# A change to a kernel

A Trainium2 kernel in raw Bass for eight cores. Each change is traced through the code before it is run; then its result is given, and at the end why.

## The inputs

From the reference program:

~~~python
kernel_name = 'mk_adaln_d2_jaxref_r8_2eeb36'
~~~

The reference program's inputs, by name, type and shape, before any split over the cores:

~~~text
L0_attn_x: float32 [16, 512, 128]
L0_attn_Wq: float32 [128, 512]
L0_attn_Wk: float32 [128, 512]
L0_attn_Wv: float32 [128, 512]
L0_attn_Wout: float32 [512, 128]
L0_attn_bout: float32 [128]
L0_ffn_w_gate: float32 [128, 8]
L0_ffn_w_expert: float32 [128, 128]
L0_ffn_b_expert: float32 [128]
L0_c: float32 [16, 128]
L0_wmod: float32 [128, 768]
L1_attn_Wq: float32 [128, 128]
L1_attn_Wk: float32 [128, 128]
L1_attn_Wv: float32 [128, 128]
L1_attn_bias_table: float32 [255, 16]
L1_attn_ln_gamma: float32 [128]
L1_attn_ln_beta: float32 [128]
L1_ffn_w_router: float32 [128, 8]
L1_ffn_w_gating: float32 [128, 8]
L1_ffn_w_gate: float32 [8, 128, 512]
L1_ffn_w_up: float32 [8, 128, 512]
L1_ffn_w_down: float32 [8, 512, 128]
L1_c: float32 [16, 128]
L1_wmod: float32 [128, 768]
~~~

## The kernel

This version passes the check below. Parts that the changes do not touch are left out, as marked.

~~~python
import numpy as np
import concourse.bass as bass
from concourse import mybir
from concourse.alu_op_type import AluOpType as ALU
from contextlib import ExitStack
F32 = mybir.dt.float32
F32R = mybir.dt.float32r
I32 = mybir.dt.int32
ACT = mybir.ActivationFunctionType
X = mybir.AxisListType.X
CORES = 8
BATCHES, S, D = 16, 512, 128
OWN = BATCHES // CORES
BEFORE = BATCHES - OWN
EARLY = 2
B = BEFORE + OWN
P = 128
NC = S // P
EPS = 1e-5
H0, DH0 = 8, 64
PAIRS = H0 // 2
HALVES = PAIRS // 2
# ... lines 23 to 26 left out
G, HG = 4, 4
QR = HG * DH1
SCALE1 = D ** -0.5
TAB = 255
E1, FF = 8, 512
FC = FF // P
TEMP = 0.1
NH = 3
# ... lines 35 to 40 stand in the diff
    def add(k, *s):
        steps.append((k, s))
    def ahead(k, p):
        if p + 1 < PAIRS:
            return [(k, ("max0", p + 1, i)) for i in range(4)], (k, ("mt0", p + 1))
        if k < last:
            return [(k + 1, ("max0", 0, i)) for i in range(4)], (k + 1, ("mt0", 0))
        return [(first, ("max1", 0, i)) for i in range(8)], (first, ("mt1", 0))
    def project(k, p):
        k, p = k + (p + 2) // PAIRS, (p + 2) % PAIRS
        add(*((k, "proj0", p) if k <= last else (first, "proj1", p)))
    def after0(k, at):
        between = {(1, 0): [("out0",), ("ln", 1)], (1, 1): [("lnb", 1)], (1, 2): [("ht", 1)], (1, 3): [("gate0",)],
                   (2, 0): [("pos",)]}
        for s in between.get(at, ()):
            add(k, *s)
    def before1(k, at):
# ... lines 58 to 74 stand in the diff
            steps.append(mixture.pop(0))
            if mixture[0][1][0] == "down":
                steps.append(mixture.pop(0))
    for s in (("load",), ("init", 0), ("ln", 0), ("lnb", 0), ("init", 1), ("ht", 0), ("scb",),
              ("proj0", 0), ("v0", 0), ("v0", 1), ("gates",), ("xp",)):
# ... lines 80 to 82 left out
    add(0, "proj0", 1)
    add(0, "init", 2)
    add(0, "mt0", 0)
    for k in range(total):
        for p in range(PAIRS):
            maxima, turned = ahead(k, p)
            prev = (k, p - 1) if p else (k - 1, PAIRS - 1)
            n = len(maxima) // 4
            def beside(spot):
                if k:
# ... lines 93 to 129 stand in the diff
            beside("d")
            project(k, p)
            beside("e")
    groups = [(k, g) for k in range(first, total) for g in range(G)]
    for n, (k, g) in enumerate(groups):
        prev, nxt = groups[n - 1] if n else None, groups[n + 1] if n + 1 < len(groups) else None
        for jc in range(NC):
# ... lines 137 to 152 stand in the diff
                    after0(last, (2, jc))
                if hp == 1:
                    if n == 0 and jc in (1, 2):
                        add(last, ("zt", "rz0")[jc - 1], HALVES - 1)
                    if n == 1:
                        after0(last, (1, jc))
                    if n == 2:
                        before1(last, (2, jc))
# ... lines 161 to 169 stand in the diff
                        add(first, *(("lnb", 4), ("ht", 3), ("route",))[jc])
                        if jc == 2:
# ... lines 172 to 182 stand in the diff
    steps += mixture[:-2] + [then[0], rest[0], then[1], rest[1]] + then[2:]
    return steps
def mixture_steps(k):
    steps = []
    for n in range(NF + 2):
        if n < NF:
            steps.append((k, ("gu", n)))
        if n >= 2:
            steps.append((k, ("down", n - 2)))
# ... lines 192 to 199 left out
        self.path, self.k, self.col = path, k, path.cols[k]
        self.prefix, self.first, self.last = path.prefix(k), k == path.counted, k == len(path.cols) - 1
# ... lines 202 to 204 left out
        self.cols, self.counted, self.last = cols, len(cols) - OWN, len(cols) - 1
        self.steps = path_steps(len(cols))
        self.batches = [Batch(self, k) for k in range(len(cols))]
        self.slot, self.before, last, n = {}, {}, [None] * (NU + 1), 0
# ... lines 209 to 221 left out
    def __init__(self, sem, per, early, base=0):
        self.sem, self.per, self.early, self.base = sem, per, early, base
    def at(self, path, batch, n=0):
        assert -self.per <= n < self.per
        if n < 0:
            batch, n = batch - 1, n + self.per
        if batch < 0:
            return self.base
        has = self.early if path.prefix(batch) else self.per
        before = sum(self.early if path.prefix(k) else self.per for k in range(batch))
        return self.base + before + min(n + 1, has)
class Chain:
    def __init__(self, sem):
        self.sem, self.n = sem, 0
    def add(self):
        self.n += 1
        return 1
def build_program(nc, x, cT, wmod, wqkv0, wout0, bout0, wg0, we0, be0, wqk1, wv1T, table, t_last,
                  gamma, beta, wr1, wgu1, wd1, counted, out):
    ctx = ExitStack()
    with ctx:
        def sb(name, shape, dt=F32):
            return ctx.enter_context(nc.sbuf_tensor(name, shape, dt))
        def sem(name):
            return ctx.enter_context(nc.semaphore(name))
# ... lines 247 to 267 left out
        neghalf = sb("neghalf", [P, NC])
        sT = sb("sT", [P, 2, B])
        modc = sb("modc", [P, 8, B])
        gam = sb("gam", [P, D])
# ... lines 272 to 285 stand in the diff
        xres = sb("xres", [P, 2, NC, D])
        qk = sb("qk", [P, 2, 2, 2, S], F32R)
        mrow = sb("mrow", [P, 2, S], F32R)
        onesr = sb("onesr", [P, P], F32R)
        xs = sb("xs", [P, 2, S], F32R)
        V = sb("V", [P, NC, H0 * DH0])
        Pt = sb("Pt", [P, NC, 2, S])
        PS = sb("PS", [P, 2, 2, S])
        zrow = sb("zrow", [P, S])
# ... lines 295 to 297 left out
        rzs = sb("rzs", [P, 2, S // QR])
# ... lines 299 to 322 left out
        zt = acc[:, :, :].rearrange("p c d -> p (c d)")
        scb = hs[:, 2, 0:2 * P].rearrange("p (l m) -> p l m", l=2)
# ... lines 325 to 341 left out
        O = ctx.enter_context(nc.psum_tensor("O", [P, S], F32))
        side = ctx.enter_context(nc.psum_tensor("Y", [P, 1, S], F32))
        ring.append(side)
        Y = side[:, 0, :].rearrange("p (c d) -> p c d", c=NC)
# ... lines 346 to 405 left out
        ot1_up = signal("ot1_up", 2 * G, 0)
# ... lines 407 to 410 left out
        ve_up = {n: signal(f"ve_up{n}", 1, int(n < 2)) for n in range(5)}
        nrm_up = {n: signal(f"nrm_up{n}", 1, int(n < 2)) for n in range(5)}
# ... lines 413 to 432 left out
        acc_up = signal("acc_up", E1, 0)
# ... lines 434 to 438 left out
        dve_a = Chain(sem("vector_a"))
        scb_up = signal("scb_up", 1, 1)
        xp_up = signal("xp_up", 1, 1)
        rstd_up = {n: signal(f"rstd_up{n}", 1, int(n < 2)) for n in range(5)}
# ... lines 443 to 450 left out
        pool_a = Chain(sem("pool_a"))
# ... lines 452 to 500 left out
        def run(eng, parts, chains=()):
            def walk(path, steps):
                for k, step in steps:
                    if step[0] in parts:
                        parts[step[0]](path.batches[k], *step[1:])
            walk(SHORT, SHORT.steps[:JOINED])
            counts = [c.n for c in chains]
            eng.wait_ge(flag_up.sem, flag_up.at(SHORT, EARLY - 1))
            with eng.If(eng.value_load(flag[0:1, 0:1], min_val=0, max_val=1) < 1):
                walk(SHORT, SHORT.steps[JOINED:])
            with eng.Else():
                for c, n in zip(chains, counts):
                    c.n = n
                walk(LONG, LONG.steps[JOINED:])
# ... lines 515 to 521 stand in the diff
            if n == NF - 2:
                return [] if ph.last else [(ph.path.batches[ph.k + 1], 0)]
            return [(ph, n + 2)] if n % 2 == 0 and (n or not ph.first) else []
        w0_parts = [slice(H0 * DH0 * q, H0 * DH0 * (q + 1)) for q in range(3)]
        def as32(ap):
            return ap.bitcast(F32)
        def normed(ph, n):
            return xin[:, :, :] if n == 0 else att[:, :, :] if n == 3 else xres[:, ph.par, :, :]
        block = ctx.enter_context(nc.Block())
        @block.sync
        def _(sp):
# ... lines 533 to 543 left out
            def init(ph, n):
                if n == 2:
                    sp.dma_start(raw1, wqk1).then_inc(s_w1, 16)
                    sp.wait_ge(s_tab, 1)
                    sp.dma_start(rawt[:, P:P + TAB], table).then_inc(s_tabx, 16)
                    for dst, src in ((wo[:, :, :], wout0.rearrange("(a p) d -> p a d", p=P)),
# ... lines 550 to 554 left out
                        sp.dma_start(dst, src).then_inc(s_small, 16)
# ... lines 556 to 564 left out
            def load(ph):
                if ph.k == 0:
                    return
                sp.wait_ge(nrm_up[0].sem, nrm_up[0].at(ph.path, ph.k - 1))
# ... lines 569 to 579 left out
        def _(pool):
# ... lines 581 to 595 left out
            pool.memset(neghalf[:, :], -0.5).then_inc(s_gconst, 1)
# ... lines 597 to 601 left out
            def scb_step(ph):
# ... lines 603 to 605 left out
                pool.tensor_copy(scb, sT[:, :, ph.col:ph.col + 1].broadcast_to([P, 2, P])).then_inc(scb_up.sem, 1)
            def xp(ph):
# ... lines 608 to 611 left out
                    pool.wait_ge(s_bo, 16)
                pool.tensor_tensor(gbo, gates[:, ph.par, 0, :], bo[:, :], ALU.mult).then_inc(pool_a.sem, pool_a.add())
                pool.wait_ge(pool_a.sem, pool_a.n)
                pool.tensor_tensor(xres[:, ph.par, :, :], xin[:, :, :], gbo.unsqueeze(1).broadcast_to([P, NC, D]),
# ... lines 616 to 627 stand in the diff
                ps = PS[:, p % 2, :, :]
                if jc == 1:
                    pool.wait_ge(z0_ps.sem, z0_ps.at(ph.path, t, p // 2 - 1))
                    pool.tensor_tensor(ps, Pt[:, 0, :, :], Pt[:, 1, :, :], ALU.add).then_inc(ps0_up.sem, 1)
# ... lines 632 to 634 left out
            def gate0(ph):
                if ph.first:
                    pool.wait_ge(s_small, 160)
                pool.tensor_tensor(gbe, gates[:, ph.par, 1, :], be[:, :], ALU.mult).then_inc(pool_a.sem, pool_a.add())
                pool.wait_ge(pool_a.sem, pool_a.n)
# ... lines 640 to 642 left out
            def v1(ph):
                t, last = ph.k, ph.path.last
                if ph.first:
                    pool.wait_ge(pv0_ps.sem, pv0_ps.at(ph.path, last, NC * PAIRS - 1))
                    pool.memset(V1[:, :, :, DH1:DH1 + 1], 1.0).then_inc(s_ones, 1)
                    pool.wait_ge(z0_ps.sem, z0_ps.at(ph.path, last, HALVES - 1))
# ... lines 649 to 651 left out
                pool.tensor_tensor(vt.rearrange("p c (h m) -> p c h m", h=H1), V1[:, :, :, 0:DH1],
                                   tlast[:, :].unsqueeze(1).unsqueeze(3).broadcast_to([P, NC, H1, DH1]),
                                   ALU.mult).then_inc(vt_up.sem, 1)
            def tv_step(ph):
                t, gate = ph.k, gates[:, ph.par, 2, :]
                pool.tensor_tensor(gbeta, gate, bet[:, :], ALU.mult).then_inc(pool_a.sem, pool_a.add())
                pool.wait_ge(pool_a.sem, pool_a.n)
                pool.tensor_tensor(gate, gate, gam[:, :], ALU.mult).then_inc(g1_up.sem, 1)
                pool.wait_ge(nrm_up[2].sem, nrm_up[2].at(ph.path, t))
# ... lines 661 to 663 left out
            def proj1(ph, g):
# ... lines 665 to 667 left out
                for h in range(HG):
                    pool.tensor_scalar(K1[g % 2][:, h, :], as32(ks[:, :]), mask[:, h:h + 1], 1.0,
                                       ALU.mult, ALU.mult).then_inc(km_up.sem, 1)
            def post1(ph):
# ... lines 672 to 682 left out
        def _(act):
            ID, EXP, TANH, COPY = ACT.Identity, ACT.Exp, ACT.Tanh, ACT.Copy
            act.wait_ge(s_c, 16)
            act.activation(cth, craw, TANH, scale=0.5).then_inc(s_th, 1)
            def init(ph, n):
# ... lines 688 to 694 left out
            def ht(ph, l):
# ... lines 696 to 700 left out
                if l != 1:
                    to = hT if l < 3 else fTs[1 - ph.first]
                    act.activation(to[:, 0, :], u[:, 0, :], ID, bias=b, scale=c).then_inc(hhi_up[l].sem, 1)
                act.activation(h32[:, :], u[:, 0, :], ID, bias=b, scale=c).then_inc(h32_up[l].sem, 1)
            def lnb(ph, n):
# ... lines 706 to 713 stand in the diff
                act.activation(V[:, 2 * i:2 * i + 2, :], unit(ph, "v0", i)[:, :, :], COPY).then_inc(v0_up.sem, 1)
            def proj0(ph, p):
                act.wait_ge(proj0_ps.sem, proj0_ps.at(ph.path, ph.k, p))
                act.activation(qk[:, p % 2, 0, :, :], unit(ph, "proj0", p)[:, :, :], COPY).then_inc(hi0_up.sem, 1)
            def mt0(ph, p):
                act.wait_ge(mt0_ps.sem, mt0_ps.at(ph.path, ph.k, p))
                act.activation(mrow[:, p % 2, :], unit(ph, "mt0", p)[:, 0, :], COPY).then_inc(m0_up.sem, 1)
            def sc0(ph, p, jc):
# ... lines 722 to 727 left out
                act.activation(Pt[:, jc, :, :], unit(ph, "sc0", p, jc)[:, :, :], EXP,
                               scale=SCALE0).then_inc(p0_up.sem, 1)
            def pv0(ph, p, jc):
# ... lines 731 to 736 left out
                act.activation(pairs_out[q % len(pairs_out)], O[:, :], COPY).then_inc(oc0_up.sem, 1)
            def z0(ph, m):
                act.wait_ge(z0_ps.sem, z0_ps.at(ph.path, ph.k, m))
                act.wait_ge(rz_up.sem, rz_up.at(ph.path, ph.k, m - 1))
                act.activation(zrow[:, :], unit(ph, "z0", m)[:, 0, :], COPY).then_inc(zc_up.sem, 1)
            def zt_step(ph, m):
                act.wait_ge(rz_up.sem, rz_up.at(ph.path, ph.k, m))
                act.wait_ge(rzt_up.sem, rzt_up.at(ph.path, ph.k, m - 1))
                act.activation(rzb[:, :, :].rearrange("p a (b c) -> p (a b) c", c=QR),
                               rzs[:, :, :].rearrange("p a b -> p (a b)").unsqueeze(2)
                               .broadcast_to([P, 2 * S // QR, QR]), COPY).then_inc(rzb_up.sem, 1)
            def gate0(ph):
                act.wait_ge(d0_up.sem, d0_up.at(ph.path, ph.k))
                act.activation(sm2[:, :, 0, :], sm[:, :, 0, :], EXP).then_inc(e0_up.sem, 1)
            def v1(ph):
                act.wait_ge(v1_ps.sem, v1_ps.at(ph.path, ph.k))
                if ph.first:
                    act.wait_ge(pv0_ps.sem, pv0_ps.at(ph.path, ph.path.last, NC * PAIRS - 1))
# ... lines 755 to 761 left out
            def tv_step(ph):
                act.wait_ge(tv_ps.sem, tv_ps.at(ph.path, ph.k))
                act.activation(tv[1 - ph.first], unit(ph, "tv")[:, 0, 0:D], COPY).then_inc(tv_up.sem, 1)
# ... lines 765 to 771 left out
            def mt1(ph, g):
                act.wait_ge(mt1_ps.sem, mt1_ps.at(ph.path, ph.k, g))
                act.activation(X1[g % 2][96:100, :], unit(ph, "mt1", g)[0:4, 0, :], COPY).then_inc(m1_up.sem, 1)
            def sc1(ph, g, jc, hp):
# ... lines 776 to 779 left out
                else:
                    act.wait_ge(pv0_ps.sem, pv0_ps.at(ph.path, ph.path.last, NC * (PAIRS - 1) + n))
                    act.wait_ge(ps0_up.sem, ps0_up.at(ph.path, ph.path.last, 3 * PAIRS - 1))
                act.activation(Pt[:, n % 4, :, :], unit(ph, "sc1", g, jc, hp)[:, :, :], EXP,
                               scale=SCALE1).then_inc(p1_up.sem, 1)
            def d1(ph, g):
# ... lines 786 to 789 left out
                act.activation(OT[g % 2][:, 0:S], O[:, :], COPY).then_inc(ot1_up.sem, 1)
                act.wait_ge(d1_ps.sem, d1_ps.at(ph.path, t, g))
                act.activation(OT[g % 2][:, S:S + 2 * P], unit(ph, "d1", g)[:, 0, 2 * P - 1::-1], COPY).then_inc(ot1_up.sem, 1)
            def weights(ph, m):
                if m == 0:
                    act.wait_ge(s_ffn, 32 * E1)
                hi_parts(ph, m)
            def route(ph):
                act.wait_ge(rt_up.sem, rt_up.at(ph.path, ph.k))
                act.activation(sm2[:, :, 0, :], sm[:, :, 0, :], EXP).then_inc(er_up.sem, 1)
                act.activation(sm2[:, :, 1, :], sm[:, :, 1, :], EXP, scale=1.0 / TEMP).then_inc(er_up.sem, 1)
            def gu(ph, n):
# ... lines 802 to 808 left out
                act.activation(th[:, n % 2, :], unit(ph, "gu", n)[:, 0, :], TANH, scale=0.5).then_inc(th_up.sem, 1)
                for b, m in pieces(ph, n):
                    hi_parts(b, m)
            def hi_parts(ph, m):
                f = ph.k
                e, q, i = m // 4, (m // 2) % 2, (m // 2) % 2
                if m >= 4 or not ph.first:
                    act.wait_ge(gu_ps.sem, gu_ps.at(ph.path, f, m - 3))
# ... lines 817 to 823 stand in the diff
        def _(dve):
            dve.memset(ones[:, :], 1.0).then_inc(s_const, 1)
            dve.memset(as32(xs[96:128, :, :]), 0.0).then_inc(s_rows, 1)
            def init(ph, n):
                if n == 0:
                    dve.wait_ge(s_th, 1)
                    dve.scalar_tensor_tensor(cth, cth, 1.0, craw, ALU.add, ALU.mult).then_inc(s_silu, 1)
                    dve.wait_ge(s_silu, 1)
                    dve.tensor_scalar(sT[:, :, :], cth, 0.5, None, ALU.mult).then_inc(s_silu, 1)
# ... lines 833 to 835 left out
                if n == 1:
# ... lines 837 to 840 left out
                    for done, q in enumerate(w0_parts, 1):
                        dve.wait_ge(s_whi, done)
                        dve.tensor_tensor(w0[:, 1, q], raw0[:, q], as32(w0[:, 0, q]), ALU.subtract).then_inc(s_w0, 1)
# ... lines 844 to 858 left out
            def gates_step(ph):
                t, n = ph.k, 1 if ph.prefix else 4
                dve.wait_ge(gates_ps.sem, gates_ps.at(ph.path, t))
                gp = unit(ph, "gates")[:, 0, 0:n * D].rearrange("p (k d) -> p k d", k=n)
                g, hv = gates[:, ph.par, 0:n, :], half[:, 0:n, :]
                dve.tensor_scalar(hv, gp, 0.0, 0.5, ALU.is_ge, ALU.subtract).then_inc(A.sem, A.add())
                dve.wait_ge(A.sem, A.n)
                dve.scalar_tensor_tensor(g, hv, 4.0, gp, ALU.mult, ALU.mult).then_inc(A.sem, A.add())
                dve.wait_ge(A.sem, A.n)
                dve.scalar_tensor_tensor(g, g, 0.5, hv, ALU.max, ALU.mult).then_inc(gates_up.sem, 1)
            def ln(ph, n):
                if n == 0:
# ... lines 871 to 895 stand in the diff
                to = hT if l < 3 else fTs[1 - ph.first]
                dve.wait_ge(h32_up[l].sem, h32_up[l].at(ph.path, ph.k))
                dve.tensor_tensor(to[:, 1, :], h32[:, :], as32(to[:, 0, :]), ALU.subtract).then_inc(hlo_up[l].sem, 1)
            def proj0(ph, p):
                i = p % 2
                dve.wait_ge(hi0_up.sem, hi0_up.at(ph.path, ph.k, p))
                dve.tensor_tensor(qk[:, i, 1, :, :], unit(ph, "proj0", p)[:, :, :], as32(qk[:, i, 0, :, :]),
                                  ALU.subtract).then_inc(lo0_up.sem, 1)
# ... lines 904 to 908 left out
            def zt_step(ph, m):
                t = ph.k
                dve.wait_ge(zc_up.sem, zc_up.at(ph.path, t, m))
# ... lines 912 to 921 stand in the diff
                dve.wait_ge(rzb_up.sem, rzb_up.at(ph.path, t, m))
                dve.transpose(rz0.rearrange("p a n -> p (a n)"), rzb[:, :, :].rearrange("p a n -> p (a n)")
                              ).then_inc(rzt_up.sem, 1)
                dve.wait_ge(rzt_up.sem, rzt_up.at(ph.path, t, m))
                for a in range(2):
# ... lines 927 to 929 left out
                    dve.tensor_tensor(o, o, rz0[:, a, :], ALU.mult).then_inc(o0_up.sem, 1)
            def wide(g):
                return g.unsqueeze(1).broadcast_to([P, NC, D])
            def out0(ph):
# ... lines 934 to 937 left out
                dve.tensor_tensor(nrm[:, :, :], y, wide(gates[:, ph.par, 0, :]), ALU.mult).then_inc(ga0_up.sem, 1)
                dve.wait_ge(ga0_up.sem, ga0_up.at(ph.path, t))
                dve.wait_ge(xp_up.sem, xp_up.at(ph.path, t))
                dve.tensor_tensor(xr, xr, nrm[:, :, :], ALU.add).then_inc(A.sem, A.add())
# ... lines 942 to 944 left out
            def gate0(ph):
# ... lines 946 to 956 left out
                dve.tensor_tensor(nrm[:, :, :], y, wide(gates[:, ph.par, 1, :]), ALU.mult).then_inc(y0_up.sem, 1)
# ... lines 958 to 960 left out
                dve.reciprocal(sc4[:, 3, :], sc4[:, 2, :]).then_inc(A.sem, A.add())
            def choose(lg, t):
                dve.tensor_reduce(sc4[:, 0, :], lg, X, ALU.max).then_inc(A.sem, A.add())
                dve.wait_ge(A.sem, A.n)
                dve.tensor_tensor(sm[:, :, 0, :], lg, w8(sc4[:, 0, :]), ALU.subtract).then_inc(d0_up.sem, 1)
                dve.wait_ge(d0_up.sem, d0_up.at(*t))
                dve.scalar_tensor_tensor(sm3[:, :, :], sm[:, :, 0, :], 0.0,
                                         rev[:, :].unsqueeze(1).broadcast_to([P, NC, E0]),
                                         ALU.is_equal, ALU.mult).then_inc(A.sem, A.add())
# ... lines 970 to 974 left out
            def count(ph):
# ... lines 976 to 983 left out
                dve.scalar_tensor_tensor(cs[:, 0, :], cs[:, 1, :], valid[:, ph.col:ph.col + 1], cs[:, 0, :],
                                         ALU.mult, ALU.add).then_inc(counts_up.sem, 1)
            def full(ph):
                dve.wait_ge(full_ps.sem, full_ps.at(ph.path, ph.k))
                dve.tensor_reduce(sc4[:, 0, 0:1], unit(ph, "full")[:, 0, 0:E0], X, ALU.min).then_inc(A.sem, A.add())
                dve.wait_ge(A.sem, A.n)
                dve.scalar_tensor_tensor(flag[:, :], sc4[:, 0, 0:1], float(CAP), valid[:, EARLY:EARLY + 1],
                                         ALU.is_lt, ALU.mult).then_inc(flag_up.sem, 1)
            def pos(ph):
# ... lines 993 to 1001 left out
                dve.tensor_tensor(sc4[:, 5, :], sc4[:, 4, :], sc4[:, 3, :], ALU.mult).then_inc(A.sem, A.add())
# ... lines 1003 to 1018 left out
            def max1(ph, g, k):
# ... lines 1020 to 1022 left out
                dve.tensor_reduce(nm1[:, g % 2, 2 * half:2 * half + 2, h], unit(ph, "max1", g, k)[:, :, :], X,
                                  ALU.max, negate=True).then_inc(max1_up.sem, 1)
            def nat(ph, g):
# ... lines 1026 to 1031 left out
                dve.reciprocal(rz1[:, :, :], o[:, :, :, DH1]).then_inc(A.sem, A.add())
                dve.wait_ge(A.sem, A.n)
                dve.tensor_tensor(a, o[:, :, :, 0:DH1],
                                  rz1[:, :, :].unsqueeze(3).broadcast_to([P, NC, HG, DH1]), ALU.mult).then_inc(A.sem, A.add())
                dve.wait_ge(A.sem, A.n)
                dve.tensor_tensor(a[:, 0:2], a[:, 0:2], d[:, :, :, 0:DH1], ALU.add).then_inc(att_up.sem, 1)
            def post1(ph):
                dve.wait_ge(tv_up.sem, tv_up.at(ph.path, ph.k))
                dve.wait_ge(att_up.sem, att_up.at(ph.path, ph.k, G - 1))
# ... lines 1041 to 1049 stand in the diff
                                  ).then_inc(A.sem, A.add())
                dve.wait_ge(A.sem, A.n)
                dve.wait_ge(xb_up.sem, xb_up.at(ph.path, t))
                dve.tensor_tensor(xr, nrm[:, :, :], xr, ALU.add).then_inc(xf_up.sem, 1)
                dve.wait_ge(xf_up.sem, xf_up.at(ph.path, t))
            def route(ph):
# ... lines 1056 to 1061 left out
                dve.tensor_tensor(d, lg, sc4[:, 0:2, :].rearrange("p a c -> p (a c)").unsqueeze(2)
                                  .broadcast_to([P, 2 * NC, E1]), ALU.subtract).then_inc(rt_up.sem, 1)
# ... lines 1064 to 1066 left out
                dve.tensor_tensor(sm3[:, :, :], sm2[:, :, 0, :], sm2[:, :, 1, :], ALU.mult).then_inc(A.sem, A.add())
                dve.wait_ge(A.sem, A.n)
                dve.reciprocal(s2, s2).then_inc(A.sem, A.add())
                dve.wait_ge(A.sem, A.n)
                s2v = s2.rearrange("p (c k) -> p c k", k=2)
                dve.tensor_tensor(sc4[:, 4, :], s2v[:, :, 0], s2v[:, :, 1], ALU.mult).then_inc(A.sem, A.add())
                dve.wait_ge(A.sem, A.n)
                dve.tensor_tensor(sm3[:, :, :], sm3[:, :, :], w8(sc4[:, 4, :]), ALU.mult).then_inc(A.sem, A.add())
# ... lines 1075 to 1079 left out
                dve.reciprocal(sc4[:, 6, :], sc4[:, 5, :]).then_inc(A.sem, A.add())
                dve.wait_ge(A.sem, A.n)
                dve.tensor_tensor(cw[:, ph.par, :, :], sm3[:, :, :], w8(sc4[:, 6, :]), ALU.mult).then_inc(cw_up.sem, 1)
            def lo_parts(ph, m):
# ... lines 1084 to 1086 left out
                dve.tensor_tensor(ws[:, i, 1, :, :], wgu[:, e, :, q * 256:(q + 1) * 256],
                                   as32(ws[:, i, 0, :, :]), ALU.subtract).then_inc(ws_up.sem, 1)
            def gu(ph, n):
                f = ph.k
                dve.wait_ge(th_up.sem, th_up.at(ph.path, f, n))
                dve.scalar_tensor_tensor(th[:, n % 2, :], th[:, n % 2, :], 1.0, unit(ph, "gu", n)[:, 0, :],
                                         ALU.add, ALU.mult).then_inc(gs_up.sem, 1)
                for b, m in pieces(ph, n):
                    lo_parts(b, m)
            def down(ph, n):
# ... lines 1097 to 1101 left out
                if e == 0:
# ... lines 1103 to 1106 left out
                    i.then_inc(acc_up.sem, 1)
                    return
                dve.wait_ge(acc_up.sem, acc_up.at(ph.path, f, e - 1))
                if e < E1 - 1:
# ... lines 1111 to 1113 left out
                    i.then_inc(acc_up.sem, 1)
                    if e < E1 - 2:
                        return
                    dve.wait_ge(acc_up.sem, acc_up.at(ph.path, f, e))
                    dve.tensor_tensor(acc[:, :, :], acc[:, :, :], wide(gates[:, ph.par, 3, :]), ALU.mult).then_inc(A.sem, A.add())
# ... lines 1119 to 1121 left out
                for c in range(NC):
                    i = dve.scalar_tensor_tensor(vt[:, c, :], ys[:, c, :], w[:, c, e:e + 1], gates[:, ph.par, 3, :],
                                                 ALU.mult, ALU.mult)
                    if c % 2:
                        half_out, done = slice(c - 1, c + 1), (last_up if c < NC - 1 else acc_up)
                        i.then_inc(done.sem, 1)
                        dve.wait_ge(done.sem, done.at(ph.path, f, 0 if c < NC - 1 else e))
# ... lines 1129 to 1135 stand in the diff
        @block.tensor
        def _(pe):
            def mm(o, lhsT, rhs, start=True, stop=True, **k):
                return pe.matmul(o, lhsT, rhs, start=start, stop=stop, **k)
            pe.wait_ge(s_const, 1)
            for _ in range(WARM):
                mm(O[:, 0:P], ones[:, :], ones[:, :])
# ... lines 1143 to 1151 left out
            def claim(ph, *s):
                use = ph.k, s
                if ph.path.before[use] is not None:
                    k, prev = ph.path.before[use]
# ... lines 1156 to 1162 left out
            def gates_step(ph):
# ... lines 1164 to 1174 left out
            def ht(ph, l):
                u = claim(ph, "ht", l)
                n = l if l < 3 else 4
                pe.wait_ge(nrm_up[n].sem, nrm_up[n].at(ph.path, ph.k))
# ... lines 1179 to 1181 left out
            def v0(ph, i2):
# ... lines 1183 to 1192 left out
            def proj0(ph, p):
# ... lines 1194 to 1214 left out
            def mt0(ph, p):
# ... lines 1216 to 1220 left out
            def sc0(ph, p, jc):
# ... lines 1222 to 1236 left out
            def pv0(ph, p, jc):
# ... lines 1238 to 1243 left out
                for h in range(2):
                    i = mm(O[64 * h:64 * h + 64, :], V[:, jc, 128 * p + 64 * h:128 * p + 64 * h + 64],
                           Pt[:, jc, h, :], start=jc == 0, stop=jc == NC - 1)
                i.then_inc(pv0_ps.sem, 1)
            def z0(ph, m):
                t = ph.k
                u = claim(ph, "z0", m)
# ... lines 1251 to 1257 stand in the diff
                t = ph.k
                if t == 0:
                    pe.wait_ge(s_small, 160)
                u = claim(ph, "out0")
# ... lines 1262 to 1269 left out
            def gate0(ph):
# ... lines 1271 to 1278 left out
            def count(ph):
# ... lines 1280 to 1285 left out
            def full(ph):
# ... lines 1287 to 1289 left out
            def pos(ph):
# ... lines 1291 to 1319 left out
            def max1(ph, g, k):
# ... lines 1321 to 1329 left out
            def mt1(ph, g):
# ... lines 1331 to 1342 left out
            def pv1(ph, g, jc):
# ... lines 1344 to 1348 left out
                if jc == 0 and (g or not ph.first):
                    pe.wait_ge(ot1_up.sem, ot1_up.at(ph.path, t, 2 * g - 2))
                elif jc == 0:
                    pe.wait_ge(oc0_up.sem, oc0_up.at(ph.path, ph.path.last, PAIRS - 1))
# ... lines 1353 to 1356 left out
            def d1(ph, g):
# ... lines 1358 to 1367 left out
            def nat(ph, g):
                t = ph.k
                u = claim(ph, "nat", g)
                pe.wait_ge(ot1_up.sem, ot1_up.at(ph.path, t, 2 * g + 1))
# ... lines 1372 to 1375 left out
            def route(ph):
# ... lines 1377 to 1382 left out
            def gu(ph, n):
                f = ph.k
                u, to = claim(ph, "gu", n), fTs[1 - ph.first]
# ... lines 1386 to 1389 left out
                for k in range(2):
                    i = split3(u[:, k, :], ws[:, i2, 0, k, c0:c0 + P], ws[:, i2, 1, k, c0:c0 + P],
                               to[:, 0, :], to[:, 1, :])
                i.then_inc(gu_ps.sem, 1)
            def down(ph, n):
                f, e, fc = ph.k, n // FC, n % FC
                pe.wait_ge(hs_up.sem, hs_up.at(ph.path, f, n))
                if n == 0 and ph.first:
# ... lines 1398 to 1407 stand in the diff
                i.then_inc(down_ps.sem, 1)
            run(pe, {"gates": gates_step, "ht": ht, "v0": v0, "proj0": proj0, "max0": max0, "mt0": mt0,
                     "sc0": sc0, "pv0": pv0, "z0": z0, "out0": out0, "gate0": gate0, "count": count, "full": full,
                     "pos": pos, "v1": v1, "tv": tv_step, "proj1": proj1, "max1": max1, "mt1": mt1, "sc1": sc1, "pv1": pv1,
                     "d1": d1, "nat": nat, "route": route, "gu": gu, "down": down})
def kernel(L0_attn_x, L0_attn_Wq, L0_attn_Wk, L0_attn_Wv, L0_attn_Wout, L0_attn_bout, L0_ffn_w_gate,
# ... lines 1414 to 1421 left out
    table = np.asarray(L1_attn_bias_table)
# ... lines 1423 to 1443 left out
    for core in range(CORES):
        own = range(OWN * core, OWN * (core + 1))
# ... lines 1446 to 1455 left out
~~~

## The check

Each version is built for the chip and then run in the instruction-level simulator with its race detector on. The run must end, and the outputs must be finite and agree with the reference within bounds. A version can fail by a data race, a semaphore race, a deadlock, NaN or inf, wrong values, a read of memory that it has not written, or a refusal by the build. The simulator fills memory that was never written with NaN and refuses most reads of bytes that still belong to an earlier tile. The race detector takes semaphore waits and drains, with what follows from them, as order. Queue order serves between TensorE's matmuls and transposes, except in the row-tile case below; on another engine it does not order a compute instruction's write after an earlier compute instruction's read, whatever the distance. It also counts as data races, when nothing orders them, two engines on one PSUM bank and 32-partition quadrant, reads included; two matmuls from different row tiles of one tiling mode into one bank and quadrant; and two Pool instructions in which different Q7 cores both read or both write the same 16 partitions, the cores being counted from each operand's start partition. A wait on an engine's compute instruction covers its earlier compute instructions. Most reads of SBUF or PSUM bytes last written under another tensor's name are refused, padding included.

## Change 1, to the kernel above

~~~diff
--- before.py
+++ after.py
@@ -35,6 +35,7 @@
 NU = 3
 NF = E1 * FC
 WARM = 11
+LATE1 = ((), (0,), (1, 2), (3,), (4, 5), (6,), (7,), ())
 def path_steps(total):
     first, last = total - OWN, total - 1
     steps, mixture = [], []
@@ -58,17 +59,18 @@
         for s in {(2, 0): [("ln", 2)], (2, 1): [("lnb", 2)], (2, 2): [("ht", 2)]}.get(at, ()):
             add(k, *s)
     def between0(k, at):
-        chosen = [("gate0",)] if k >= first else [("count",)]
-        then = [("pos",)] if k >= first else [("full",)] if k == EARLY - 1 else []
-        for s in {(1, "a"): [("out0",), ("ln", 1)], (1, "c"): [("lnb", 1)], (1, "e"): [("ht", 1)],
-                  (2, "a"): chosen, (2, "b"): then}.get(at, ()):
+        if k == first:
+            table = {(0, "e"): [("out0",), ("ln", 1)], (1, "b"): [("lnb", 1)], (1, "c"): [("ht", 1)],
+                     (1, "e"): [("gate0",)], (2, "b"): [("pos",), ("ln", 2)], (2, "c"): [("lnb", 2)],
+                     (2, "d"): [("ht", 2)]}
+        else:
+            table = {(0, "e"): [("out0",), ("ln", 1)], (1, "c"): [("lnb", 1)], (1, "e"): [("ht", 1)],
+                     (2, "a"): [("count",)], (3, "a"): [("full",)] if k == EARLY - 1 else []}
+        for s in table.get(at, ()):
             add(k, *s)
     def opening0(k, at):
-        for s in {(0, "b"): [("load",)], (1, "e"): [("ln", 0)], (2, "b"): [("scb",), ("lnb", 0)],
+        for s in {(0, "a"): [("load",)], (1, "d"): [("ln", 0)], (2, "a"): [("scb",), ("lnb", 0)],
                   (2, "c"): [("ht", 0)], (3, "a"): [("gates",), ("xp",)]}.get(at, ()):
-            add(k, *s)
-    def opening1(k, at):
-        for s in {(2, "b"): [("ln", 2)], (2, "c"): [("lnb", 2)], (2, "d"): [("ht", 2)]}.get(at, ()):
             add(k, *s)
     def mix():
         if any(s[0] == "gu" for _, s in mixture):
@@ -93,37 +95,34 @@
                     between0(k - 1, (p, spot))
                 if k < last:
                     opening0(k + 1, (p, spot))
-                else:
-                    opening1(first, (p, spot))
             add(k, "sc0", p, 0)
             add(k, "sc0", p, 1)
             add(k, "sum0", p, 1)
-            steps.extend(maxima[:n])
             beside("a")
             if prev[0] >= 0:
+                if p % 2 == 0:
+                    add(prev[0], "z0", prev[1] // 2)
                 add(prev[0], "pv0", prev[1], 2)
                 add(prev[0], "pv0", prev[1], 3)
                 if p % 2 == 0:
-                    add(prev[0], "z0", prev[1] // 2)
-            if p == 0 and k:
-                add(k, "v0", 0)
-                add(k, "v0", 1)
+                    add(prev[0], "zt", prev[1] // 2)
             if k == 0 and p in (1, 2):
                 add(0, "init", 2 + p)
             if 0 < PAIRS * k + p <= E1:
                 add(k, "expert", PAIRS * k + p - 1)
-            steps.extend(maxima[n:2 * n])
+            steps.extend(maxima[:2 * n])
             beside("b")
             add(k, "sc0", p, 2)
             add(k, "sc0", p, 3)
             add(k, "sum0", p, 2)
             add(k, "sum0", p, 3)
-            if prev[0] >= 0 and p % 2 == 0:
-                add(prev[0], "zt", prev[1] // 2)
             steps.extend(maxima[2 * n:])
+            beside("c")
             if prev[0] >= 0 and p % 2 == 0:
                 add(prev[0], "rz0", prev[1] // 2)
-            beside("c")
+            if p == 0 and k:
+                add(k, "v0", 0)
+                add(k, "v0", 1)
             add(k, "pv0", p, 0)
             add(k, "pv0", p, 1)
             steps.append(turned)
@@ -137,16 +136,17 @@
             for hp in range(2):
                 add(k, "sc1", g, jc, hp)
                 if n == jc == hp == 0:
+                    add(last, "z0", HALVES - 1)
                     add(last, "pv0", PAIRS - 1, 2)
                     add(last, "pv0", PAIRS - 1, 3)
-                    add(last, "z0", HALVES - 1)
                 elif jc == hp == 0:
                     add(prev[0], "pv1", prev[1], NC - 1)
                     add(prev[0], "d1", prev[1])
                 if g == 0 and (jc, hp) in ((0, 0), (2, 0)):
                     add(k, "v1" if jc == 0 else "tv")
                 if nxt:
-                    add(nxt[0], "max1", nxt[1], 2 * jc + hp)
+                    for m in LATE1[2 * jc + hp]:
+                        add(nxt[0], "max1", nxt[1], m)
                 if jc and not hp:
                     add(k, "pv1", g, jc - 1)
                 if n == 2 and not hp:
@@ -161,9 +161,11 @@
                     if prev and jc == 1:
                         add(prev[0], "nat", prev[1])
                     if n == G:
-                        for s in ((), ("post1",), ("norm1",), ("ln", 4))[jc:jc + 1]:
+                        for s in ((), ("post1",), ("norm1",), ("gain1",))[jc:jc + 1]:
                             if s:
                                 add(first, *s)
+                            if jc == NC - 1:
+                                add(first, "ln", 4)
                     if n == G + 1 and jc < 2:
                         add(first, "weights", 2 * jc)
                     if n == G + 1 and jc < 3:
@@ -172,11 +174,11 @@
                             mixture = mixture_steps(first)
                 if k == last and g:
                     mix()
+        if nxt:
+            add(nxt[0], "mt1", nxt[1])
         if n + 2 < len(groups):
             add(groups[n + 2][0], "proj1", groups[n + 2][1])
-        if nxt:
-            add(nxt[0], "mt1", nxt[1])
-    for s in (("pv1", G - 1, NC - 1), ("d1", G - 1), ("nat", G - 1), ("post1",), ("norm1",), ("ln", 4), ("lnb", 4), ("ht", 3), ("route",)):
+    for s in (("pv1", G - 1, NC - 1), ("d1", G - 1), ("nat", G - 1), ("post1",), ("norm1",), ("gain1",), ("ln", 4), ("lnb", 4), ("ht", 3), ("route",)):
         add(last, *s)
         mix()
     rest, then = mixture[-2:], mixture_steps(last)
@@ -272,14 +274,14 @@
         bet = sb("bet", [P, D])
         xin = sb("xin", [P, NC, D])
         gates = sb("gates", [P, 2, 4, D])
-        st = sb("st", [P, NC, 6])
-        mv = sb("mv", [P, NC, 2])
-        ve = sb("ve", [P, NC])
-        negmean = sb("negmean", [P, NC])
+        st = [sb(f"st{i}", [P, NC, 6]) for i in range(2)]
+        mv = [sb(f"mv{i}", [P, NC, 2]) for i in range(2)]
+        ve = [sb(f"ve{i}", [P, NC]) for i in range(2)]
+        negmean = [sb(f"negmean{i}", [P, NC]) for i in range(2)]
         valid = sb("valid", [P, B])
         flag = sb("flag", [P, 1], I32)
-        rstd = sb("rstd", [P, NC])
-        shift = sb("shift", [P, NC])
+        rstd = [sb(f"rstd{i}", [P, NC]) for i in range(2)]
+        shift = [sb(f"shift{i}", [P, NC]) for i in range(2)]
         nrm = sb("nrm", [P, NC, D])
         h32 = sb("h32", [P, S])
         hT = sb("hT", [P, 2, S], F32R)
@@ -515,7 +517,7 @@
         def unit(ph, *s):
             return ring[ph.path.slot[ph.k, s]]
         def products(ph, e):
-            return O[:, :].rearrange("p (c d) -> p c d", c=NC) if ph.last and e % 2 else Y
+            return O[:, :].rearrange("p (c d) -> p c d", c=NC) if e % 2 and (ph.last or e == E1 - 1) else Y
         def turn(ph, n):
             return (n if ph.first else NF + n) % NH
         def pieces(ph, n):
@@ -616,12 +618,9 @@
                                    ALU.add).then_inc(xp_up.sem, 1)
             def ln(ph, n):
                 pool.wait_ge(ve_up[n].sem, ve_up[n].at(ph.path, ph.k))
-                if n == 3:
-                    pool.tensor_tensor(rstd[:, :], ve[:, :], neghalf[:, :], ALU.pow).then_inc(rstd_up[n].sem, 1)
-                    return
-                pool.tensor_tensor(rstd[:, :], ve[:, :], neghalf[:, :], ALU.pow).then_inc(pool_a.sem, pool_a.add())
+                pool.tensor_tensor(rstd[n == 0][:, :], ve[n == 0][:, :], neghalf[:, :], ALU.pow).then_inc(pool_a.sem, pool_a.add())
                 pool.wait_ge(pool_a.sem, pool_a.n)
-                pool.tensor_tensor(shift[:, :], negmean[:, :], rstd[:, :], ALU.mult).then_inc(rstd_up[n].sem, 1)
+                pool.tensor_tensor(shift[n == 0][:, :], negmean[n == 0][:, :], rstd[n == 0][:, :], ALU.mult).then_inc(rstd_up[n].sem, 1)
             def sum0(ph, p, jc):
                 t = ph.k
                 pool.wait_ge(p0_up.sem, p0_up.at(ph.path, t, NC * p + jc))
@@ -706,8 +705,10 @@
                 src = normed(ph, n)
                 act.wait_ge(rstd_up[n].sem, rstd_up[n].at(ph.path, ph.k))
                 for c in range(NC):
-                    i = act.activation(nrm[:, c, :], src[:, c, :], ID, bias=shift[:, c:c + 1], scale=rstd[:, c:c + 1])
+                    i = act.activation(nrm[:, c, :], src[:, c, :], ID, bias=shift[n == 0][:, c:c + 1], scale=rstd[n == 0][:, c:c + 1])
                 i.then_inc(nrm_up[n].sem, 1)
+            def norm1(ph):
+                lnb(ph, 3)
             def v0(ph, i):
                 act.wait_ge(v0_ps.sem, v0_ps.at(ph.path, ph.k, i))
                 act.wait_ge(pv0_ps.sem, pv0_ps.at(ph.path, ph.k, -1))
@@ -817,7 +818,7 @@
                     act.wait_ge(ws_up.sem, ws_up.at(ph.path, f, m // 2 - 1))
                 act.activation(ws[:, i, 0, :, :], wgu[:, e, :, q * 256:(q + 1) * 256], COPY
                                ).then_inc(wshi_up.sem, 1)
-            run(act, {"init": init, "weights": weights, "lnb": lnb, "ht": ht, "v0": v0, "proj0": proj0, "mt0": mt0, "sc0": sc0,
+            run(act, {"init": init, "weights": weights, "lnb": lnb, "norm1": norm1, "ht": ht, "v0": v0, "proj0": proj0, "mt0": mt0, "sc0": sc0,
                     "pv0": pv0, "z0": z0, "zt": zt_step, "gate0": gate0, "v1": v1,
                       "tv": tv_step, "proj1": proj1, "mt1": mt1, "sc1": sc1, "d1": d1, "route": route, "gu": gu})
         @block.vector
@@ -871,25 +872,15 @@
                     dve.wait_ge(x_in.sem, x_in.at(ph.path, ph.k, 15))
                 src = normed(ph, n)
                 for c in range(NC):
-                    i = dve.bn_stats(st[:, c, :], src[:, c, :])
+                    i = dve.bn_stats(st[n == 0][:, c, :], src[:, c, :])
                 i.then_inc(A.sem, A.add())
                 dve.wait_ge(A.sem, A.n)
                 for c in range(NC):
-                    i = dve.bn_aggr(mv[:, c, :], st[:, c, :])
+                    i = dve.bn_aggr(mv[n == 0][:, c, :], st[n == 0][:, c, :])
                 i.then_inc(A.sem, A.add())
                 dve.wait_ge(A.sem, A.n)
-                if n != 3:
-                    dve.tensor_scalar(negmean[:, :], mv[:, :, 0], -1.0, None, ALU.mult)
-                dve.tensor_scalar(ve[:, :], mv[:, :, 1], EPS, None, ALU.add).then_inc(ve_up[n].sem, 1)
-            def lnb(ph, n):
-                dve.wait_ge(rstd_up[n].sem, rstd_up[n].at(ph.path, ph.k))
-                if n != 3:
-                    return
-                src = normed(ph, n)
-                for c in range(NC):
-                    i = dve.tensor_scalar(nrm[:, c, :], src[:, c, :], mv[:, c, 0:1], rstd[:, c:c + 1],
-                                          ALU.subtract, ALU.mult)
-                i.then_inc(nrm_up[n].sem, 1)
+                dve.tensor_scalar(negmean[n == 0][:, :], mv[n == 0][:, :, 0], -1.0, None, ALU.mult)
+                dve.tensor_scalar(ve[n == 0][:, :], mv[n == 0][:, :, 1], EPS, None, ALU.add).then_inc(ve_up[n].sem, 1)
             def ht(ph, l):
                 if l == 1:
                     return
@@ -912,10 +903,13 @@
                 dve.transpose(zt, zrow[:, :]).then_inc(A.sem, A.add())
                 dve.wait_ge(A.sem, A.n)
                 dve.wait_ge(rzb_up.sem, rzb_up.at(ph.path, t, m - 1))
+                dve.reciprocal(rzs[:, :, :], zt[:, ::QR].unsqueeze(1).broadcast_to([P, 2, S // QR])
+                               ).then_inc(A.sem, A.add())
+                dve.wait_ge(A.sem, A.n)
                 for a in range(2):
-                    for r in range(NC):
-                        own = QR * (2 * a + r // 2)
-                        i = dve.reciprocal(rzs[QR * r:QR * r + QR, a, :], zt[own:own + QR, ::QR])
+                    for h in range(2):
+                        own, to = QR * (2 * h + a), QR * (2 * h + 1 - a)
+                        i = dve.tensor_copy(rzs[to:to + QR, a, :], rzs[own:own + QR, a, :])
                 i.then_inc(rz_up.sem, 1)
             def rz0_step(ph, m):
                 t = ph.k
@@ -1041,9 +1035,8 @@
                 dve.tensor_tensor(att[:, :, :], att[:, :, :], wide(tv[1 - ph.first]), ALU.add).then_inc(A.sem, A.add())
                 dve.wait_ge(A.sem, A.n)
                 ln(ph, 3)
-            def norm1(ph):
+            def gain1(ph):
                 t, xr = ph.k, xres[:, ph.par, :, :]
-                lnb(ph, 3)
                 dve.wait_ge(nrm_up[3].sem, nrm_up[3].at(ph.path, t))
                 dve.wait_ge(g1_up.sem, g1_up.at(ph.path, t))
                 dve.tensor_tensor(nrm[:, :, :], nrm[:, :, :], wide(gates[:, ph.par, 2, :]), ALU.mult
@@ -1129,7 +1122,7 @@
                         dve.wait_ge(A.sem, A.n)
                         dve.tensor_tensor(acc[:, half_out, :], acc[:, half_out, :], vt[:, half_out, :], ALU.add
                                           ).then_inc(fout_up.sem, 1)
-            run(dve, {"init": init, "gates": gates_step, "ln": ln, "lnb": lnb, "norm1": norm1, "ht": ht, "proj0": proj0,
+            run(dve, {"init": init, "gates": gates_step, "ln": ln, "gain1": gain1, "ht": ht, "proj0": proj0,
                     "max0": max0, "zt": zt_step, "rz0": rz0_step,
                       "out0": out0, "gate0": gate0, "count": count, "full": full, "pos": pos, "proj1": proj1,
                       "max1": max1, "nat": nat, "weights": lo_parts, "post1": post1, "route": route, "gu": gu, "down": down}, [dve_a])
@@ -1251,7 +1244,7 @@
                 pe.wait_ge(ps0_up.sem, ps0_up.at(ph.path, t, 6 * m + 5))
                 for a in range(2):
                     for h in range(2):
-                        r = QR * (2 * a + h)
+                        r = QR * (2 * h + a)
                         i = mm(u[r:r + QR, 0, :], ones[:, 0:QR], PS[:, a, h, :])
                 i.then_inc(z0_ps.sem, 1)
             def out0(ph):
@@ -1398,10 +1391,10 @@
                     k, prev = ph.path.last_aside
                     sig, m = freed_by(prev)
                     pe.wait_ge(sig.sem, sig.at(ph.path, k, m))
-                if fc == 0 and ph.last and e == 1:
-                    pe.wait_ge(ot1_up.sem, ot1_up.at(ph.path, f, 2 * G - 2))
+                if fc == 0 and ph.first and e == E1 - 1:
+                    pe.wait_ge(ot1_up.sem, ot1_up.at(ph.path, ph.path.last, 2 * G - 2))
                 elif fc == 0:
-                    pe.wait_ge(acc_up.sem, acc_up.at(ph.path, f, e - 2 if ph.last and e else e - 1))
+                    pe.wait_ge(acc_up.sem, acc_up.at(ph.path, f, e - 2 if ph.last else e - 1))
                 for c in range(NC):
                     i = mm(products(ph, e)[:, c, :], hs[:, turn(ph, n), c * P:(c + 1) * P], wd[:, e, fc, :],
                            start=fc == 0 and c == 0, stop=fc == FC - 1 and c == NC - 1, skip_group_check=True)
~~~

### Trace

1. Hunks in order.
- `LATE1` is new: which `max1` pieces go at each of eight `sc1` places.
- `between0`/`opening0` move `out0`, `ln`, `lnb`, `ht`, `gate0`, `full`, `load` and `scb`; `opening1` is folded in.
- The pair loop puts `z0` before `pv0` 2 and 3, `zt` right after, and `v0` after `rz0`; `max0` pieces shift.
- Layer 1 takes `z0` first, max1 by `LATE1`, a new step `gain1`, and `mt1` before `proj1`.
- `st`, `mv`, `ve`, `negmean`, `rstd`, `shift` become pairs indexed by `n == 0`.
- `products` gives PSUM tensor `O` to the first own batch at e=7.
- Norm 3 moves from Vector to Scalar; Pool computes `shift` for it too.
- `zt_step` has one wide reciprocal and four copies; PE `z0` rows change to `2*h+a`.
- PE `down` waits change for `O` and `Y`.

2. Z layout. QR is 32, so `zt[:, ::QR]` and `S // QR` give 16 columns. PE now puts PS[a,h] in quadrant 2h+a: (0,0)→0, (1,0)→1, (0,1)→2, (1,1)→3. The Scalar copy fills all of `zrow`. The 32×32 transpose gives zt[32q+i, 32b] = zrow[32q, 32b+i], so the reciprocal writes 1/z of quadrant q into both `a` slots. Output rows 0-63 are h=0 and 64-127 are h=1. Slot a is right in quadrant 2h+a; the other quadrant is 2h+1-a. The copies are a=0,h=0: q0→q1; h=1: q2→q3; a=1,h=0: q1→q0; h=1: q3→q2. Each a slot is distinct, so no copy reads what another writes. The values equal those of the old loop.

3. Ordering in that step. Is the read of the reciprocal's output ordered? `.then_inc(A.sem, A.add())` and the following wait cover it. Does Scalar still read the old `rzs`? `rzb_up.at(ph.path, t, m - 1)` is waited before the write. Is `zt` still being read when the next transpose lands? Scalar `z0` waits `rz_up` m-1 before raising `zc_up`, which Vector awaits. Operands are SBUF, 32-partition starts, one input each: legal.

4. Could moved `z0`/`zt` deadlock? All engines walk one list. PE `z0(m)` waits `ps0_up` 6m+5, the six sums of pairs 2m and 2m+1, all issued in the previous pair. Pool `sum0(k,0,1)` waits the previous batch's `z0`; on Pool it stands after the sums PE needs, and PE needs only earlier sums. At p=2 `sum0(k,2,1)` waits z0 m=0, whose sums belong to pairs 0 and 1. Scalar `zt` waits `rz_up` m and `rzt_up` m-1; Vector's `zt` needs only Scalar's earlier `z0` and, by `rzb_up` m-1, Scalar's `zt` of m-1, and rz0(m-1) is two pairs back. No backward wait is formed. For the last half, `z0` now precedes `pv0` 2 and 3, while Vector's zt is later still. This holds.

5. Norm scratch. Vector `lnb`, with its wait on `rstd_up`, is gone. What orders the next write of `ve[0]` after Pool's read? ln1(k-1) is followed by Vector's `count` or `gate0`, which waits on PE work on the transposed norm; that comes after Scalar's `lnb`, after `rstd_up`. ln2 is followed by Vector `ht`, which waits `h32_up[2]`. ln3 is followed by `gain1` with `nrm_up[3]`. ln4 is followed by Vector `ht(3)`. ln0 uses index 1; Vector `ht(0)` stands before the next ln0. The same chains cover Pool overwriting `rstd`/`shift` after Scalar reads. ln0(k+1) at (1,"d") and ln1 at (0,"e") use different halves.

6. `nrm` is still one buffer. Order per batch is out0 (0,e), lnb1 (1,c), ht1 (1,e), lnb0 (2,a), ht0 (2,c). Scalar's `lnb0` follows its own ht1, fed by PE's transposes. For k=first: lnb1 b, ht1 c, gate0 e, pos and ln2 at (2,b), lnb2 c; Vector issues ln2 after pos, so `rstd_up[2]` reaches Scalar after those reads of `nrm`.

7. Norm 3 on Scalar. `normed(ph,3)` is `att`; Scalar waits `rstd_up[3]`, which follows Vector's `ln(ph,3)`, so `att` is final. Bias -mean·rstd and scale rstd give the same value. `nat(last,0)` writes `att` at group 5, jc=1; Vector's `gain1` at group 4, jc=3 has already waited `nrm_up[3]`. `negmean[0]` is now written for n=3, and `norm1` is registered on Scalar, `gain1` on Vector.

8. `O` for the first batch's e=7. down n=28 is its first matmul and waits `ot1_up.at(..., 2 * G - 2)`, value seven of last: Scalar's copy of O for g=3. Does down 28 precede `d1(last,3)` in the list? Mixing starts in group 5 after jc=2 and gives at most about 4 there, 8 each in groups 6 and 7: about 20. Trip i pops gu i and down i-2, so down 28 needs trip 30. `d1` is the second tail step, near trip 21. No deadlock.

9. Reuse. last e=0 writes Y and waits at n=-2, meaning first e=6, Y's last reader. last e=1 writes O and waits at n=-1, meaning first e=7. e=2 waits e=0. First e=1..6 wait e-1. The left-out line defining `ys` presumably uses `products`; it is unseen.

10. `LATE1` lists 0 to 7 once each, all before `mt1(nxt)`. proj1 of group n+2 reuses parity n%2, after sc1 of group n; mt1 uses the other parity. Group 1's proj1 comes from `project(last,3)`.

11. `v0` after rz0: Scalar still waits `pv0_ps.at(..., -1)`, issued earlier at p=0. hT of batch k is replaced only at (2,c), or (2,d) by ht2; the last proj0 is at p=1. `scb` at (2,a) precedes gates at (3,a).

12. `full` moves to (3,"a") of k=2. `JOINED` and the column lists are left out. Both paths give equal step names there, and count(2) comes only at k=3, so `cs` is right. More of batch 3 (scb, lnb, ht, proj0) now lies before `full`; load and ln of batch 3 already did, which requires the same batch on both paths. Nothing printed contradicts this.

13. Weighing. No printed line gives a fault. The riskiest new access is the first batch's e=7 product into O, closed by the `ot1_up` wait and by `e - 2 if ph.last`. Residual doubt lies in unseen waits and `JOINED`. The forecast is a pass.

Verdict before the run: it passes the check (chance of passing: 77 in 100).

### Result

The version passed the check.

## Why change 1 passed

A near version failed with a data race:

~~~text
RaceCondition: Single-core race (core 0)
WRITE(negmean) without proper synchronization with prior op READ(negmean) which is Pool instruction #55, but this WRITE is only synchronized with Pool instructions through #52.
Prior Instruction I-285 :  PL TensorTensor wait:S[pool_a]>=5 out=[dt.float32@shift_set:[[4, 128], [1, 4]]] in=[dt.float32@negmean_set:[[4, 128], [1, 4]], dt.float32@rstd_set:[[4, 128], [1, 4]]] op=AluOpType.mult  update:S[rstd_up1]++1
[cut]
~~~

From that version to this one (the hunks that bear on the fault; one other is left out):

~~~diff
--- before.py
+++ after.py
@@ -275,12 +275,12 @@
         xin = sb("xin", [P, NC, D])
         gates = sb("gates", [P, 2, 4, D])
-        st = sb("st", [P, NC, 6])
-        mv = sb("mv", [P, NC, 2])
-        ve = sb("ve", [P, NC])
-        negmean = sb("negmean", [P, NC])
+        st = [sb(f"st{i}", [P, NC, 6]) for i in range(2)]
+        mv = [sb(f"mv{i}", [P, NC, 2]) for i in range(2)]
+        ve = [sb(f"ve{i}", [P, NC]) for i in range(2)]
+        negmean = [sb(f"negmean{i}", [P, NC]) for i in range(2)]
         valid = sb("valid", [P, B])
         flag = sb("flag", [P, 1], I32)
-        rstd = sb("rstd", [P, NC])
-        shift = sb("shift", [P, NC])
+        rstd = [sb(f"rstd{i}", [P, NC]) for i in range(2)]
+        shift = [sb(f"shift{i}", [P, NC]) for i in range(2)]
         nrm = sb("nrm", [P, NC, D])
         h32 = sb("h32", [P, S])
@@ -619,7 +619,7 @@
             def ln(ph, n):
                 pool.wait_ge(ve_up[n].sem, ve_up[n].at(ph.path, ph.k))
-                pool.tensor_tensor(rstd[:, :], ve[:, :], neghalf[:, :], ALU.pow).then_inc(pool_a.sem, pool_a.add())
+                pool.tensor_tensor(rstd[n == 0][:, :], ve[n == 0][:, :], neghalf[:, :], ALU.pow).then_inc(pool_a.sem, pool_a.add())
                 pool.wait_ge(pool_a.sem, pool_a.n)
-                pool.tensor_tensor(shift[:, :], negmean[:, :], rstd[:, :], ALU.mult).then_inc(rstd_up[n].sem, 1)
+                pool.tensor_tensor(shift[n == 0][:, :], negmean[n == 0][:, :], rstd[n == 0][:, :], ALU.mult).then_inc(rstd_up[n].sem, 1)
             def sum0(ph, p, jc):
                 t = ph.k
@@ -873,13 +873,13 @@
                 src = normed(ph, n)
                 for c in range(NC):
-                    i = dve.bn_stats(st[:, c, :], src[:, c, :])
+                    i = dve.bn_stats(st[n == 0][:, c, :], src[:, c, :])
                 i.then_inc(A.sem, A.add())
                 dve.wait_ge(A.sem, A.n)
                 for c in range(NC):
-                    i = dve.bn_aggr(mv[:, c, :], st[:, c, :])
+                    i = dve.bn_aggr(mv[n == 0][:, c, :], st[n == 0][:, c, :])
                 i.then_inc(A.sem, A.add())
                 dve.wait_ge(A.sem, A.n)
-                dve.tensor_scalar(negmean[:, :], mv[:, :, 0], -1.0, None, ALU.mult)
-                dve.tensor_scalar(ve[:, :], mv[:, :, 1], EPS, None, ALU.add).then_inc(ve_up[n].sem, 1)
+                dve.tensor_scalar(negmean[n == 0][:, :], mv[n == 0][:, :, 0], -1.0, None, ALU.mult)
+                dve.tensor_scalar(ve[n == 0][:, :], mv[n == 0][:, :, 1], EPS, None, ALU.add).then_inc(ve_up[n].sem, 1)
             def ht(ph, l):
                 if l == 1:
~~~

The narrow place is the norm scratch. In the original kernel, Vector's `lnb` ran `dve.wait_ge(rstd_up[n].sem, ...)`, so a later `negmean` write came after Pool's read. The change deletes that step. Vector's `ht` returns for `l == 1`, so it adds no order after `ln(k-1, 1)` either. Now, in the loop of batch k, `ln(k-1, 1)` stands at (0,"e") and `ln(k+1, 0)` at (1,"d"), and no printed Vector wait between them covers the Pool read.

The near version kept one `negmean`. Its message names Pool #55, the multiply of `negmean` by `rstd` that updates `rstd_up1`, so the reader is norm 1. The write was ordered with Pool only through #52. The writer is not named. The reader is norm 1 and the repair moves only norm 0 to another buffer, so the writer is a norm 0; by the step list it is that of batch k+1.

`negmean[n == 0]` gives norm 0 index 1 and the other norms index 0, so these two no longer meet. Index 1 is next written one batch later, after Vector's `ht(0)` has waited `h32_up[0]`. Index 0 is guarded by `h32_up` after norms 2 and 4, and by `nrm_up[3]` after norm 3. After norm 1 it is guarded by `count` or `gate0`, whose waits are partly left out.

The rule, from the check's statement and the message: a cross-engine write after a read needs a semaphore chain.

On a chip. No chip run of this version is shown, and a pass in the simulator leaves that open.

The trace in hindsight. The forecast was right. Step 5 decided it: it saw that Vector's wait on `rstd_up` was gone and that norm 0 and norm 1 use different halves. No step that the verdict rests on is false. One phrase of step 4 is: the six sums that PE `z0(m)` needs are not all issued in the previous pair, since those of pair 2m are issued one pair earlier. They still precede `z0(m)`, so the conclusion holds. The last step ranked the `O` product as the riskiest access, while the near run shows that the scratch split was essential.

Step 5 rests on left-out waits in `count`, `gate0` and Scalar's `ht`. Step 9 presumes `ys`, and step 12 leans on the unseen `JOINED` and column lists. The pass settles these doubts for the simulator, on the paths that the run took. Recounted: `down` 28 is e=7, and 19 mixing trips precede the tail (three in group 5, since the mixture is made at jc=2, hp=1, and eight in each of groups 6 and 7), within the trace's "about 20". `2 * G - 2` is the seventh of last's eight counts, 15 in all with the first batch's eight.

To carry over. When a step holding a cross-engine wait is removed and its neighbours are moved closer, list each scratch buffer's next writer and find the remaining wait that covers the other engine's last read. If there is none, check that the two uses have separate buffers.
